# A change to a kernel

A Trainium2 kernel in raw Bass. Each change is traced through the code before it is run; then its result is given, and at the end why.

## The inputs

From the reference program:

~~~python
kernel_name = 'mk_dlrm_tower_d1_rec_r8_ae8f63'
~~~

The reference program's inputs, by name, type and shape:

~~~text
dense_ctx: float32 [512, 16]
ids: int32 [512, 27]
tbl_0: float32 [1000, 128]
tbl_1: float32 [125000, 128]
tbl_2: float32 [12500, 128]
tbl_3: float32 [1000, 128]
tbl_4: float32 [12500, 128]
tbl_5: float32 [1250, 128]
tbl_6: float32 [1000, 128]
tbl_7: float32 [12500, 128]
tbl_8: float32 [1250, 128]
tbl_9: float32 [1000, 128]
tbl_10: float32 [1250, 128]
tbl_11: float32 [1250, 128]
tbl_12: float32 [12500, 128]
tbl_13: float32 [12500, 128]
tbl_14: float32 [1000, 128]
tbl_15: float32 [12500, 128]
tbl_16: float32 [1250, 128]
tbl_17: float32 [1000, 128]
tbl_18: float32 [1250, 128]
tbl_19: float32 [12500, 128]
tbl_20: float32 [1000, 128]
tbl_21: float32 [1000, 128]
tbl_22: float32 [12500, 128]
tbl_23: float32 [1000, 128]
tbl_24: float32 [1000, 128]
tbl_25: float32 [1000, 128]
tbl_26: float32 [1000, 128]
W_top1: float32 [367, 512]
b_top1: float32 [512]
W_top2: float32 [512, 256]
b_top2: float32 [256]
W_top3: float32 [256, 1]
~~~

## The kernel

This version passes the check below.

~~~python
from contextlib import ExitStack
import concourse.bass as bass
from concourse import mybir
F32 = mybir.dt.float32
F16 = mybir.dt.float16
BF16 = mybir.dt.bfloat16
I32 = mybir.dt.int32
U32 = mybir.dt.uint32
ALU = mybir.AluOpType
ACT = mybir.ActivationFunctionType
P = 128
DMA = 16
FEATURES = 27
GROUP = 4
LOOKED_UP = [range(0, 9, 3), range(14, 20, 3)]
GATHERED = [range(1, 13, 3), range(2, 14, 3), range(9, 21, 3), range(13, 25, 3), range(23, 27), range(20, 22)]
FIRST = ["u0", "u1", "u2", "g0", "u3", "g1", "u4", "g2", "g3", "u5", "g4", "u6"]
LAST_LOOK_UP = 3
KEEP_WARM = 12
SIDE = FEATURES - 1
PER_BANK = 16
CHUNKS = 8
def pair_of(i):
    return i * (i - 1) // 2
def span(group):
    return slice(group[0], group[-1] + 1, group.step)
def build(nc, dense_ctx, ids, tables, W_top1, b_top1, W_top2, b_top2, W_top3, y):
    batch, n_dense = dense_ctx.shape
    d = tables[0].shape[1]
    n_in, n_h1 = W_top1.shape
    n_h2 = W_top2.shape[1]
    pairs = pair_of(FEATURES)
    tiles = batch // P
    k1 = [(k, min(P, n_in - k)) for k in range(0, n_in, P)]
    m1, m2 = n_h1 // P, n_h2 // P
    half1 = m1 // 2
    zt_cut = len(k1) - 1
    k_last = k1[-1][1]
    rounds = P // PER_BANK
    half_rounds = rounds // 2
    assert m2 == 2 and d == P and n_in == pairs + n_dense
    looked_groups = [*LOOKED_UP, GATHERED[-1]]
    looked = [f for group in looked_groups for f in group]
    gathered = [f for group in GATHERED for f in group]
    n_look = len(looked) - len(GATHERED[-1])
    assert sorted(looked[:n_look] + gathered) == list(range(FEATURES))
    rows = tables[looked[0]].shape[0]
    assert all(tables[f].shape[0] == rows for f in looked) and rows % CHUNKS == 0 and rows <= 2048
    V = rows // CHUNKS
    V16 = V // 16 * 16
    dve_banks = (len(GATHERED) + 1) // 2
    act_banks = len(GATHERED) // 2
    n_tables = len(looked)
    last_group = len(GATHERED) - 1
    group_of = [g for g, group in enumerate(looked_groups) for _ in group]
    place_of = [n for group in looked_groups for n in range(len(group))]
    with ExitStack() as ctx:
        def sb(name, shape, dt=F32):
            return ctx.enter_context(nc.sbuf_tensor(name, shape, dt))
        def ps(name, shape):
            return ctx.enter_context(nc.psum_tensor(name, shape, F32))
        def sem(name):
            return ctx.enter_context(nc.semaphore(name))
        ident = sb("ident", [P, P])
        ident16 = sb("ident16", [P, P], F16)
        vocab_col = sb("vocab_col", [V, CHUNKS], I32)
        vocab = sb("vocab", [V, CHUNKS, P], F16)
        ids_all = sb("ids_all", [P, tiles, FEATURES], I32)
        ids16 = sb("ids16", [P, n_tables, tiles], F16)
        ids_row = sb("ids_row", [V, n_tables, batch], F16)
        onehot = sb("onehot", [V, n_tables, CHUNKS, P], BF16)
        tbl = sb("tbl", [V, n_tables, CHUNKS, d])
        rest = sb("rest", [V, n_tables, CHUNKS, d])
        third = sb("third", [V, n_tables, CHUNKS, d], BF16)
        X = sb("X", [P, 2, len(gathered), d])
        ET = sb("ET", [P, P, FEATURES])
        G = sb("G", [SIDE, SIDE, P])
        Z = sb("Z", [P, n_in])
        ZT = sb("ZT", [P, len(k1), P])
        h1T = sb("h1T", [P, m1, P])
        h2T = sb("h2T", [P, m2, P])
        w1 = sb("w1", [P, len(k1), n_h1])
        w2 = sb("w2", [P, m1, n_h2])
        w3 = sb("w3", [P, m2])
        b1 = sb("b1", [P, m1])
        b2 = sb("b2", [P, m2])
        y_sb = sb("y_sb", [P, tiles])
        ps_x = [ps(f"ps_x{i}", [P, GROUP, P]) for i in range(2)]
        ps_l = [ps(f"ps_l{i}", [P, GROUP, P]) for i in range(2)]
        ps_g = [ps(f"ps_g{i}", [P, GROUP, P]) for i in range(2)]
        ps_m = [ps(f"ps_m{i}", [P, GROUP, P]) for i in range(2)]
        ps_z = ps_m[0][:, :, :].rearrange("p a b -> p (a b)")
        ps_zt = ps_m
        ps_h1 = ps_g
        ps_h2 = ps_m
        ps_y = ps_g[0]
        ps_look = [*ps_l, ps_x[last_group % 2]]
        ps_ids = [*ps_x, *ps_l, *ps_g, ps_m[0]]
        def high(x):
            return x.bitcast(BF16)[:, 1::2]
        ident_zero, ident_ready, ident16_ready = sem("ident_zero"), sem("ident_ready"), sem("ident16_ready")
        numbered, vocab_ready = sem("numbered"), sem("vocab_ready")
        ids_in, ids16_ready = sem("ids_in"), sem("ids16_ready")
        ids_spread = sem("ids_spread")
        row_ready = sem("row_ready")
        tbl_in = [sem(f"tbl_in{k}") for k in range(n_tables)]
        rest_ready, third_ready = sem("rest_ready"), sem("third_ready")
        onehot_ready = sem("onehot_ready")
        looked_up = [sem(f"looked_up{k}") for k in range(n_look)]
        x_in = [[sem(f"x_in{b}{g}") for g in range(len(GATHERED))] for b in range(2)]
        dense_in, w1_in, w2_in, small_in = sem("dense_in"), sem("w1_in"), sem("w2_in"), sem("small_in")
        turned = [sem(f"turned{g}") for g in range(len(GATHERED))]
        et_x = [sem("et_x_dve"), sem("et_x_act")]
        et_l = [sem("et_l_dve"), sem("et_l_act")]
        dots = sem("dots")
        g_dve, g_act = sem("g_dve"), sem("g_act")
        z_laid = sem("z_laid")
        z_kept = sem("z_kept")
        z_turned = sem("z_turned")
        zt_dve, zt_act = sem("zt_dve"), sem("zt_act")
        h1_done = sem("h1_done")
        h1_dve, h1_act = sem("h1_dve"), sem("h1_act")
        h2_done = sem("h2_done")
        h2_dve, h2_act = sem("h2_dve"), sem("h2_act")
        y_done, y_kept, y_out = sem("y_done"), sem("y_kept"), sem("y_out")
        dense_tiles = dense_ctx.rearrange("(p t) c -> t p c", t=tiles)
        block = ctx.enter_context(nc.Block())
        @block.sync
        def _(sp):
            sp.dma_start(ids_all[:, :, :], ids.rearrange("(p t) f -> p t f", t=tiles)).then_inc(ids_in, DMA)
            for k, f in enumerate(looked):
                table = tables[f].rearrange("(v c) d -> v (c d)", c=CHUNKS)
                to = tbl[:, k, :, :].rearrange("v c d -> v (c d)")
                sp.dma_start(to[0:V16, :], table[0:V16, :]).then_inc(tbl_in[k], DMA)
                sp.dma_start(to[V16:V, :], table[V16:V, :]).then_inc(tbl_in[k], DMA)
            sp.dma_start(Z[:, pairs:n_in], dense_tiles[0, :, :]).then_inc(dense_in, DMA)
            for c, (k, kn) in enumerate(k1):
                sp.dma_start(w1[0:kn, c, :], W_top1[k:k + kn, :]).then_inc(w1_in, DMA)
            sp.dma_start(w2[:, :, :], W_top2.rearrange("(c p) n -> p c n", p=P)).then_inc(w2_in, DMA)
            with sp.Fori(1, tiles) as t:
                sp.wait_ge(z_turned, t)
                sp.dma_start(Z[:, pairs:n_in], dense_tiles[t, :, :]).then_inc(dense_in, DMA)
            sp.wait_ge(y_kept, tiles)
            sp.dma_start(y.rearrange("(p t) o -> p (t o)", t=tiles), y_sb[:, :]).then_inc(y_out, DMA)
            sp.wait_ge(y_out, DMA)
        @block.gpsimd
        def _(pool):
            pool.memset(ident[:, :], 0.0).then_inc(ident_zero, 1)
            pool.iota(vocab_col[:, :], pattern=[[1, CHUNKS]], base=0, channel_multiplier=CHUNKS).then_inc(numbered, 1)
            pool.wait_ge(ident_zero, 1)
            pool.affine_select(out=ident[:, :], in_=ident[:, :], compare_op=ALU.not_equal, fill=1.0,
                               base=0, pattern=[[-1, P]], channel_multiplier=1).then_inc(ident_ready, 1)
            pool.wait_ge(ids_in, DMA)
            for t in range(tiles):
                q = 0
                for g, group in enumerate(GATHERED if t else GATHERED[:-1]):
                    if t >= 2:
                        pool.wait_ge(turned[g], t - 1)
                    for f in group:
                        pool.indirect_dma_start(
                            out=X[:, t % 2, q, :], out_offset=None, in_=tables[f][:, :],
                            in_offset=bass.IndirectOffsetOnAxis(ap=ids_all[:, t, f:f + 1].bitcast(U32), axis=0),
                        ).then_inc(x_in[t % 2][g], DMA)
                        q += 1
        @block.tensor
        def _(pe):
            def look_up(k, half, t):
                g, n = group_of[k], place_of[k]
                if half == 0:
                    if n == 0 and t:
                        pe.wait_ge(et_l[g], t)
                    if k == n_look:
                        pe.wait_ge(et_x[last_group % 2], last_group // 2)
                    if t == 0:
                        pe.wait_ge(third_ready, k + 1)
                    pe.wait_ge(onehot_ready, (n_tables + (t - 1) * n_look if t else 0) + k + 1)
                for c in range(half * CHUNKS // 2, (half + 1) * CHUNKS // 2):
                    for part, values in enumerate((high(tbl[:, k, c, :]), high(rest[:, k, c, :]), third[:, k, c, :])):
                        last = pe.matmul(ps_look[g][:, n, :], values, onehot[:, k, c, :],
                                         start=(c == 0 and part == 0), stop=(c == CHUNKS - 1 and part == 2))
                if half and k < n_look:
                    last.then_inc(looked_up[k], 1)
                elif half and k == n_tables - 1:
                    last.then_inc(turned[last_group], 1)
            def turn(g, t):
                group = GATHERED[g]
                q = sum(len(x) for x in GATHERED[:g])
                loads = t // 2 + 1 if t % 2 or g < last_group else t // 2
                pe.wait_ge(x_in[t % 2][g], loads * DMA * len(group))
                before = t * (dve_banks, act_banks)[g % 2] + g // 2
                if before:
                    pe.wait_ge(et_x[g % 2], before)
                for n in range(len(group)):
                    last = pe.transpose(ps_x[g % 2][:, n, :], X[:, t % 2, q + n, :], ident[:, :])
                last.then_inc(turned[g], 1)
            def products(t):
                todo = [(k, half) for k in range(n_look) for half in range(2)] if t + 1 < tiles else []
                def look_up_next():
                    if todo:
                        look_up(*todo.pop(0), t + 1)
                    elif t + 1 == tiles:
                        for _ in range(KEEP_WARM):
                            pe.matmul(ps_l[0][:, 0, :], ident16[:, :], ident16[:, :], start=True, stop=True)
                if todo:
                    look_up_next()
                pe.wait_ge(et_x[0], (t + 1) * dve_banks)
                pe.wait_ge(et_x[1], (t + 1) * act_banks)
                pe.wait_ge(et_l[0], t + 1)
                pe.wait_ge(et_l[1], t + 1)
                if t:
                    pe.wait_ge(y_kept, t)
                for r in range(rounds):
                    if r >= 2:
                        pe.wait_ge((g_dve, g_act)[r % 2], t * half_rounds + r // 2)
                    bank = ps_g[r % 2][:, :, :].rearrange("p a b -> p (a b)")
                    for n in range(PER_BANK):
                        p = r * PER_BANK + n
                        last = pe.matmul(bank[0:SIDE, n * SIDE:(n + 1) * SIDE], ET[:, p, 0:SIDE],
                                         ET[:, p, 1:FEATURES], start=True, stop=True)
                    last.then_inc(dots, 1)
                look_up_next()
                pe.wait_ge(g_dve, (t + 1) * half_rounds)
                pe.wait_ge(g_act, (t + 1) * half_rounds)
                for i in range(1, FEATURES):
                    last = pe.transpose(ps_z[:, pair_of(i):pair_of(i + 1)], G[0:i, i - 1, :], ident[0:i, 0:i])
                last.then_inc(z_laid, 1)
                look_up_next()
                pe.wait_ge(z_kept, t + 1)
                pe.wait_ge(dense_in, (t + 1) * DMA)
                for c, (k, kn) in enumerate(k1):
                    bank, slot = (ps_zt[0], c) if c < zt_cut else (ps_zt[1], 0)
                    last = pe.transpose(bank[0:kn, slot, :], Z[:, k:k + kn], ident[:, :])
                last.then_inc(z_turned, 1)
                look_up_next()
                pe.wait_ge(zt_dve, t + 1)
                pe.wait_ge(zt_act, t + 1)
                for m in range(m1):
                    for c, (k, kn) in enumerate(k1):
                        last = pe.matmul(ps_h1[1 - m // half1][:, m % half1, :], w1[0:kn, c, m * P:(m + 1) * P],
                                         ZT[0:kn, c, :], start=(c == 0), stop=(c == len(k1) - 1))
                    if m % half1 == half1 - 1:
                        last.then_inc(h1_done, 1)
                look_up_next()
                for half in range(2):
                    if half == 0:
                        pe.wait_ge(h1_act, (t + 1) * half1)
                    else:
                        pe.wait_ge(h1_dve, (t + 1) * half1)
                    for m in range(m2):
                        for c in range(half * half1, (half + 1) * half1):
                            last = pe.matmul(ps_h2[1 - m][:, 0, :], w2[:, c, m * P:(m + 1) * P], h1T[:, c, :],
                                             start=(c == 0), stop=(c == m1 - 1))
                        if half:
                            last.then_inc(h2_done, 1)
                look_up_next()
                pe.wait_ge(h2_act, t + 1)
                pe.wait_ge(h2_dve, t + 1)
                for c in range(m2):
                    last = pe.matmul(ps_y[:, 0, 0:1], h2T[:, c, :], w3[:, c:c + 1],
                                     start=(c == 0), stop=(c == m2 - 1))
                last.then_inc(y_done, 1)
                look_up_next()
                return todo
            pe.wait_ge(ident16_ready, 1)
            pe.wait_ge(ids16_ready, len(looked_groups))
            for k in range(n_tables):
                for t in range(tiles):
                    last = pe.matmul(ps_ids[k][0:V, t, :], ids16[:, k, t:t + 1].to_broadcast([P, V]), ident16[:, :],
                                     start=True, stop=True)
                last.then_inc(ids_spread, 1)
            pe.wait_ge(row_ready, n_tables)
            pe.wait_ge(ident_ready, 1)
            for step in FIRST:
                if step[0] == "u":
                    look_up(int(step[1:]), 0, 0)
                    look_up(int(step[1:]), 1, 0)
                else:
                    turn(int(step[1:]), 0)
            pe.wait_ge(w1_in, len(k1) * DMA)
            pe.wait_ge(w2_in, DMA)
            pe.wait_ge(small_in, 3 * DMA)
            left = products(0)
            for t in range(1, tiles):
                for g in range(len(GATHERED)):
                    turn(g, t)
                    share = -(-len(left) // (LAST_LOOK_UP - g + 1)) if 1 <= g <= LAST_LOOK_UP else 0
                    for _ in range(share):
                        look_up(*left.pop(0), t)
                left = products(t)
        def et_part(group, bank):
            return ET[:, :, span(group)].rearrange("d p f -> d f p"), bank[:, 0:len(group), :]
        def g_round(r):
            to = G[:, :, r * PER_BANK:(r + 1) * PER_BANK].rearrange("j i p -> j p i")
            bank = ps_g[r % 2][:, :, :].rearrange("p a b -> p (a b)")
            return to, bank[0:SIDE, 0:PER_BANK * SIDE].rearrange("j (p i) -> j p i", i=SIDE)
        @block.vector
        def _(dve):
            def make_onehot(k, t):
                shape = [V, CHUNKS, P]
                mine = ids_row[:, k, bass.ds(t * P, P)].unsqueeze(1).to_broadcast(shape)
                dve.tensor_tensor(onehot[:, k, :, :], mine, vocab[:, :, :], ALU.is_equal).then_inc(onehot_ready, 1)
            def cut(k):
                def flat(x):
                    return x[:, k, :, :].rearrange("v c d -> v (c d)")
                dve.wait_ge(tbl_in[k], 2 * DMA)
                dve.tensor_tensor(flat(rest), flat(tbl), high(flat(tbl)), ALU.subtract).then_inc(rest_ready, 1)
                dve.wait_ge(rest_ready, k + 1)
                dve.tensor_tensor(flat(third), flat(rest), high(flat(rest)), ALU.subtract).then_inc(third_ready, 1)
            def keep_looked_up(t):
                dve.wait_ge(looked_up[len(LOOKED_UP[0]) - 1], t + 1)
                dve.tensor_copy(*et_part(LOOKED_UP[0], ps_l[0])).then_inc(et_l[0], 1)
            def keep_gathered(g, t):
                dve.wait_ge(turned[g], t + 1)
                dve.tensor_copy(*et_part(GATHERED[g], ps_x[0])).then_inc(et_x[0], 1)
            def make_next_first(t):
                dve.wait_ge(looked_up[0], t + 1)
                make_onehot(0, t + 1)
            def products(t, more):
                for r in range(0, rounds, 2):
                    dve.wait_ge(dots, t * rounds + (r + 1))
                    dve.tensor_copy(*g_round(r)).then_inc(g_dve, 1)
                    if more:
                        for k in range(1 + (n_look - 1) * (r // 2) // half_rounds,
                                       1 + (n_look - 1) * (r // 2 + 1) // half_rounds):
                            dve.wait_ge(looked_up[k], t + 1)
                            make_onehot(k, t + 1)
                dve.wait_ge(z_laid, t + 1)
                dve.tensor_copy(Z[:, 0:pairs], ps_z[:, 0:pairs]).then_inc(z_kept, 1)
                dve.wait_ge(z_turned, t + 1)
                dve.tensor_copy(ZT[:, 0:zt_cut, :], ps_zt[0][:, 0:zt_cut, :]).then_inc(zt_dve, 1)
                dve.wait_ge(h1_done, t * 2 + 2)
                for m in range(half1, m1):
                    dve.tensor_scalar(h1T[:, m, :], ps_h1[0][:, m - half1, :], b1[:, m:m + 1], 0.0, ALU.add, ALU.max) \
                       .then_inc(h1_dve, 1)
                dve.wait_ge(h2_done, t * m2 + 2)
                dve.tensor_scalar(h2T[:, 1, :], ps_h2[0][:, 0, :], b2[:, 1:2], 0.0, ALU.add, ALU.max) \
                   .then_inc(h2_dve, 1)
                if more:
                    keep_looked_up(t + 1)
                dve.wait_ge(y_done, t + 1)
                dve.tensor_copy(y_sb[:, bass.ds(t, 1)], ps_y[:, 0, 0:1]).then_inc(y_kept, 1)
            dve.wait_ge(ids_in, DMA)
            k = 0
            for group in looked_groups:
                dve.tensor_copy(ids16[:, k:k + len(group), :],
                                ids_all[:, :, span(group)].rearrange("p t f -> p f t")).then_inc(ids16_ready, 1)
                k += len(group)
            dve.wait_ge(ident_ready, 1)
            dve.tensor_copy(ident16[:, :], ident[:, :]).then_inc(ident16_ready, 1)
            dve.wait_ge(vocab_ready, 1)
            for k in range(n_tables):
                cut(k)
                dve.wait_ge(row_ready, k + 1)
                make_onehot(k, 0)
            make_next_first(0)
            dve.wait_ge(small_in, 3 * DMA)
            products(0, True)
            with dve.Fori(1, tiles - 1) as t:
                keep_gathered(0, t)
                make_next_first(t)
                for g in range(2, len(GATHERED), 2):
                    keep_gathered(g, t)
                products(t, True)
            for g in range(0, len(GATHERED), 2):
                keep_gathered(g, tiles - 1)
            products(tiles - 1, False)
        @block.scalar
        def _(act):
            def keep_looked_up(g, t):
                act.wait_ge(looked_up[len(LOOKED_UP[0]) - 1 if g == 0 else n_look - 1], t + 1)
                act.copy(*et_part(LOOKED_UP[g], ps_l[g])).then_inc(et_l[g], 1)
            def keep_gathered(g, t):
                act.wait_ge(turned[g], t + 1)
                act.copy(*et_part(GATHERED[g], ps_x[g % 2])).then_inc(et_x[g % 2], 1)
            def products(t):
                for r in range(1, rounds, 2):
                    act.wait_ge(dots, t * rounds + (r + 1))
                    act.copy(*g_round(r)).then_inc(g_act, 1)
                act.wait_ge(z_turned, t + 1)
                act.copy(ZT[0:k_last, zt_cut, :], ps_zt[1][0:k_last, 0, :]).then_inc(zt_act, 1)
                act.wait_ge(h1_done, t * 2 + 1)
                for m in range(half1):
                    act.activation(h1T[:, m, :], ps_h1[1][:, m, :], ACT.Relu, bias=b1[:, m:m + 1]).then_inc(h1_act, 1)
                act.wait_ge(h2_done, t * m2 + 1)
                act.activation(h2T[:, 0, :], ps_h2[1][:, 0, :], ACT.Relu, bias=b2[:, 0:1]).then_inc(h2_act, 1)
            act.wait_ge(numbered, 1)
            act.copy(vocab[:, :, :], vocab_col[:, :].unsqueeze(2).to_broadcast([V, CHUNKS, P])).then_inc(vocab_ready, 1)
            for k in range(n_tables):
                act.wait_ge(ids_spread, k + 1)
                act.copy(ids_row[:, k, :].rearrange("v (t p) -> v t p", p=P), ps_ids[k][0:V, :, :]) \
                   .then_inc(row_ready, 1)
            with nc.allow_non_contiguous_dma(reason="biases and W_top3, one value per partition"):
                act.dma_start(b1[:, :], b_top1.rearrange("(m p) -> p m", p=P)).then_inc(small_in, DMA)
                act.dma_start(b2[:, :], b_top2.rearrange("(m p) -> p m", p=P)).then_inc(small_in, DMA)
                act.dma_start(w3[:, :], W_top3.rearrange("(m p) o -> p (m o)", p=P)).then_inc(small_in, DMA)
            for step in FIRST:
                n = int(step[1:])
                if step[0] == "g":
                    keep_gathered(n, 0)
                elif n == n_tables - 1:
                    keep_gathered(last_group, 0)
                elif n < n_look and place_of[n] == len(LOOKED_UP[group_of[n]]) - 1:
                    keep_looked_up(group_of[n], 0)
            act.wait_ge(small_in, 3 * DMA)
            products(0)
            with act.Fori(1, tiles) as t:
                for g in range(1, len(GATHERED), 2):
                    keep_gathered(g, t)
                    if g == LAST_LOOK_UP:
                        keep_looked_up(1, t)
                products(t)
def kernel(**inputs):
    import numpy as np
    import concourse.bacc as bacc
    from concourse import mybir
    from concourse.bass_utils import run_bass_kernel_spmd
    nc = bacc.Bacc("TRN2", target_bir_lowering=False, num_devices=1)
    arrays, aps = {}, {}
    for name, value in inputs.items():
        value = np.ascontiguousarray(value)
        arrays[f"in_{name}"] = value
        aps[name] = nc.dram_tensor(f"in_{name}", value.shape, mybir.dt.from_np(value.dtype),
                                   kind="ExternalInput").ap()
    batch = inputs["ids"].shape[0]
    y = nc.dram_tensor("out_y", (batch, 1), mybir.dt.float32, kind="ExternalOutput").ap()
    tables = [aps[f"tbl_{f}"] for f in range(FEATURES)]
    build(nc, aps["dense_ctx"], aps["ids"], tables, aps["W_top1"], aps["b_top1"], aps["W_top2"], aps["b_top2"],
          aps["W_top3"], y)
    result = run_bass_kernel_spmd(nc, [arrays], core_ids=[0])
    return result.results[0]["out_y"]
~~~

## The check

Each version is built for the chip and then run in the instruction-level simulator with its race detector on. The run must end, and the outputs must be finite and agree with the reference within bounds. A version can fail by a data race, a semaphore race, a deadlock, NaN or inf, wrong values, a read of memory that it has not written, or a refusal by the build. The simulator fills memory that was never written with NaN and refuses most reads of bytes that still belong to an earlier tile.

## Change 1, to the kernel above

~~~diff
--- before.py
+++ after.py
@@ -14,9 +14,9 @@
 GROUP = 4
 LOOKED_UP = [range(0, 9, 3), range(14, 20, 3)]
 GATHERED = [range(1, 13, 3), range(2, 14, 3), range(9, 21, 3), range(13, 25, 3), range(23, 27), range(20, 22)]
-FIRST = ["u0", "u1", "u2", "g0", "u3", "g1", "u4", "g2", "g3", "u5", "g4", "u6"]
+FIRST = ["u0", "u1", "u2", "g0", "u3", "g1", "u4", "g2", "g3", "n0", "u5", "g4", "u6"]
 LAST_LOOK_UP = 3
-KEEP_WARM = 12
+KEEP_WARM = 10
 SIDE = FEATURES - 1
 PER_BANK = 16
 CHUNKS = 8
@@ -105,7 +105,7 @@
         row_ready = sem("row_ready")
         tbl_in = [sem(f"tbl_in{k}") for k in range(n_tables)]
         rest_ready, third_ready = sem("rest_ready"), sem("third_ready")
-        onehot_ready = sem("onehot_ready")
+        onehot_ready = [sem(f"onehot_ready{k}") for k in range(n_tables)]
         looked_up = [sem(f"looked_up{k}") for k in range(n_look)]
         x_in = [[sem(f"x_in{b}{g}") for g in range(len(GATHERED))] for b in range(2)]
         dense_in, w1_in, w2_in, small_in = sem("dense_in"), sem("w1_in"), sem("w2_in"), sem("small_in")
@@ -173,7 +173,7 @@
                         pe.wait_ge(et_x[last_group % 2], last_group // 2)
                     if t == 0:
                         pe.wait_ge(third_ready, k + 1)
-                    pe.wait_ge(onehot_ready, (n_tables + (t - 1) * n_look if t else 0) + k + 1)
+                    pe.wait_ge(onehot_ready[k], t + 1)
                 for c in range(half * CHUNKS // 2, (half + 1) * CHUNKS // 2):
                     for part, values in enumerate((high(tbl[:, k, c, :]), high(rest[:, k, c, :]), third[:, k, c, :])):
                         last = pe.matmul(ps_look[g][:, n, :], values, onehot[:, k, c, :],
@@ -194,15 +194,17 @@
                     last = pe.transpose(ps_x[g % 2][:, n, :], X[:, t % 2, q + n, :], ident[:, :])
                 last.then_inc(turned[g], 1)
             def products(t):
-                todo = [(k, half) for k in range(n_look) for half in range(2)] if t + 1 < tiles else []
+                ahead = sum(step[0] == "n" for step in FIRST) if t == 0 else 0
+                todo = [(k, half) for k in range(ahead, n_look) for half in range(2)] if t + 1 < tiles else []
                 def look_up_next():
                     if todo:
                         look_up(*todo.pop(0), t + 1)
-                    elif t + 1 == tiles:
+                def fill_wait():
+                    look_up_next()
+                    if t + 1 == tiles:
                         for _ in range(KEEP_WARM):
                             pe.matmul(ps_l[0][:, 0, :], ident16[:, :], ident16[:, :], start=True, stop=True)
-                if todo:
-                    look_up_next()
+                look_up_next()
                 pe.wait_ge(et_x[0], (t + 1) * dve_banks)
                 pe.wait_ge(et_x[1], (t + 1) * act_banks)
                 pe.wait_ge(et_l[0], t + 1)
@@ -218,20 +220,20 @@
                         last = pe.matmul(bank[0:SIDE, n * SIDE:(n + 1) * SIDE], ET[:, p, 0:SIDE],
                                          ET[:, p, 1:FEATURES], start=True, stop=True)
                     last.then_inc(dots, 1)
-                look_up_next()
+                fill_wait()
                 pe.wait_ge(g_dve, (t + 1) * half_rounds)
                 pe.wait_ge(g_act, (t + 1) * half_rounds)
                 for i in range(1, FEATURES):
                     last = pe.transpose(ps_z[:, pair_of(i):pair_of(i + 1)], G[0:i, i - 1, :], ident[0:i, 0:i])
                 last.then_inc(z_laid, 1)
-                look_up_next()
+                fill_wait()
                 pe.wait_ge(z_kept, t + 1)
                 pe.wait_ge(dense_in, (t + 1) * DMA)
                 for c, (k, kn) in enumerate(k1):
                     bank, slot = (ps_zt[0], c) if c < zt_cut else (ps_zt[1], 0)
                     last = pe.transpose(bank[0:kn, slot, :], Z[:, k:k + kn], ident[:, :])
                 last.then_inc(z_turned, 1)
-                look_up_next()
+                fill_wait()
                 pe.wait_ge(zt_dve, t + 1)
                 pe.wait_ge(zt_act, t + 1)
                 for m in range(m1):
@@ -274,6 +276,9 @@
                 if step[0] == "u":
                     look_up(int(step[1:]), 0, 0)
                     look_up(int(step[1:]), 1, 0)
+                elif step[0] == "n":
+                    look_up(int(step[1:]), 0, 1)
+                    look_up(int(step[1:]), 1, 1)
                 else:
                     turn(int(step[1:]), 0)
             pe.wait_ge(w1_in, len(k1) * DMA)
@@ -298,7 +303,7 @@
             def make_onehot(k, t):
                 shape = [V, CHUNKS, P]
                 mine = ids_row[:, k, bass.ds(t * P, P)].unsqueeze(1).to_broadcast(shape)
-                dve.tensor_tensor(onehot[:, k, :, :], mine, vocab[:, :, :], ALU.is_equal).then_inc(onehot_ready, 1)
+                dve.tensor_tensor(onehot[:, k, :, :], mine, vocab[:, :, :], ALU.is_equal).then_inc(onehot_ready[k], 1)
             def cut(k):
                 def flat(x):
                     return x[:, k, :, :].rearrange("v c d -> v (c d)")
@@ -348,11 +353,14 @@
             dve.wait_ge(ident_ready, 1)
             dve.tensor_copy(ident16[:, :], ident[:, :]).then_inc(ident16_ready, 1)
             dve.wait_ge(vocab_ready, 1)
-            for k in range(n_tables):
-                cut(k)
-                dve.wait_ge(row_ready, k + 1)
-                make_onehot(k, 0)
-            make_next_first(0)
+            for step in FIRST:
+                k = int(step[1:])
+                if step[0] == "u":
+                    cut(k)
+                    dve.wait_ge(row_ready, k + 1)
+                    make_onehot(k, 0)
+                elif step == "n0":
+                    make_next_first(0)
             dve.wait_ge(small_in, 3 * DMA)
             products(0, True)
             with dve.Fori(1, tiles - 1) as t:
~~~

### Trace

1. The diff, hunk by hunk.
   - `FIRST` gains `"n0"` between `"g3"` and `"u5"`; `KEEP_WARM` goes from 12 to 10.
   - `onehot_ready` becomes a list of `n_tables` semaphores.
   - `look_up` waits on `onehot_ready[k]` for `t + 1`.
   - PE `products`: `ahead` shortens `todo` for t = 0; `fill_wait` wraps `look_up_next` with warm-up matmuls into `ps_l[0]`; the opening call loses its `if todo`.
   - The calls after the dots, after `z_laid` and after `z_turned` become `fill_wait()`.
   - The PE loop over `FIRST` issues both halves of `look_up(0, ., 1)` at `"n0"`.
   - `make_onehot` increments `onehot_ready[k]`.
   - The DVE prologue walks `FIRST` and runs `make_next_first(0)` at `"n0"`.

2. Constants. `LOOKED_UP` is 0,3,6 and 14,17, so `n_look` = 5. `GATHERED[-1]` is 20,21, so `n_tables` = 7. `group_of` = 0,0,0,1,1,2,2 and `place_of` = 0,1,2,0,1,0,1. `rounds` = 128/16 = 8 and `half_rounds` = 4. `products(0, True)` and `dve.Fori(1, tiles - 1)` show that `tiles` is above 1, so `todo` for t = 0 is not empty.

3. Does every user of `FIRST` understand `"n0"`? PE has its own branch. DVE compares `step == "n0"`, and `g` steps match neither branch. ACT computes n = 0: it is not `"g"`, not 6, and `place_of[0]` = 0 differs from `len(LOOKED_UP[0]) - 1` = 2, so ACT does nothing. Closed by `elif n < n_look and place_of[n] == len(LOOKED_UP[group_of[n]]) - 1`.

4. Do the per-table semaphores count correctly? Each `make_onehot(k, 0)` brings `onehot_ready[k]` to 1, and the next to 2. For k = 5 and 6 only t = 0 is used, waiting for 1. For table 0, the second increment follows `dve.wait_ge(looked_up[0], t + 1)`, so it comes after the PE has finished reading the first onehot. The seven semaphores replace one.

5. Can the prologue block at `"n0"`? DVE order is u0 to u4, n0, u5, u6. At n0 it waits `looked_up[0]` >= 1, incremented by PE in the second half of u0. PE's u0 needs `third_ready` 1 and `onehot_ready[0]` 1, both from DVE's u0, and `row_ready` 7 from ACT, which waits on `ids_spread` from PE's own earlier matmuls. None of these depends on DVE's n0.
   PE at n0 has issued u0 to u4 and g0 to g3. `look_up(0, 0, 1)` waits `et_l[0]` >= 1, which ACT supplies at its u2 step after `looked_up[2]` >= 1, and `onehot_ready[0]` >= 2, supplied by DVE's n0. Both arrive. The two halves finish and `looked_up[0]` becomes 2.

6. Is that early write of PSUM safe? It goes to `ps_l[0][:, 0, :]` with `start` at c = 0. The Trainium skill's PSUM page says a first matmul clears the written bits, not the data, over the whole bank in the quadrants written. Slots 1 and 2 of that bank are closed groups that ACT has already copied, as `et_l[0]` >= 1 establishes. No group is open there, so nothing is lost.

7. PE's u5 after n0 waits `et_x[1]` >= `last_group // 2` = 2, from ACT's copies of g1 and g3, then `third_ready` >= 6 and `onehot_ready[5]` >= 1 from DVE's u5. DVE cuts still run in order 0 to 6, so `rest_ready` and `third_ready` match `k + 1`. The step g4 waits `et_x[0]` >= 2, which ACT gives after g2. The prologue ends on all engines.

8. Now `products(0)` on PE. `ahead` = 1, so `todo` starts at (1,0): (1,0),(1,1),(2,0),(2,1),(3,0),(3,1),(4,0),(4,1). The first statement after the definitions is `look_up_next()`, which runs `look_up(1, 0, 1)`. Here n = `place_of[1]` = 1, so there is no `et_l` wait. t is 1, so there is no `third_ready` wait. What remains is `pe.wait_ge(onehot_ready[1], 2)`.
   Before the change the opening item was (0,0), whose onehot `make_next_first(0)` had made ahead of `products`. The question is who makes table 1's second onehot now.

9. The increments of `onehot_ready[1]`. The prologue's `make_onehot(1, 0)` gives 1. `make_next_first` only handles table 0. The only other maker is DVE `products`, under `if more`, with k in `range(1 + 4 * (r // 2) // 4, 1 + 4 * (r // 2 + 1) // 4)`. For r = 0 this is `range(1, 2)`, so k = 1, and its own wait `looked_up[1]` >= 1 is already met.
   But ahead of it in the same iteration stands `dve.wait_ge(dots, t * rounds + (r + 1))`, that is `dots` >= 1, followed by the copy of round 0.

10. Who raises `dots` to 1? Only PE, at `last.then_inc(dots, 1)` after the sixteen matmuls of round r = 0. In PE program order that loop comes after the opening `look_up_next()`, so after the wait `onehot_ready[1]` >= 2. PE cannot pass the wait to reach it: the wait sits earlier in its own instruction stream. The reorder window the skill gives TensorE only pulls weight loads ahead of matmuls in flight; it does not carry a matmul's semaphore increment past a blocked wait.
    So PE waits for DVE's `make_onehot(1, 1)`, and DVE waits for PE's first `dots`. The cycle is closed.

11. Can any other engine break it? ACT in `products(0)` waits `dots` >= 2 at r = 1 and never touches `onehot_ready`. SP waits `z_turned` >= 1, which PE raises much later. GPSIMD waits `turned` values or finishes; it increments only `x_in` from there on. No engine supplies either missing increment, on any schedule.

12. The remaining places, briefly. Later tiles would have `ahead` = 0, and `(0, 0)` at the start of `products(1)` waits `onehot_ready[0]` >= 3, which DVE's `make_next_first(1)` makes before its own `products`; that pattern is sound. On the last tile the warm matmuls write `ps_l[0]` after `pe.wait_ge(et_l[0], t + 1)`, since `fill_wait` is first called after that line. `ident16` is fp16 in both operands, as before. None of this is reached.

13. Weighing. The early lookup of table 0 itself is ordered, and the accesses before it show no unordered pair. The certain fault is the shift of the opening item in `products(0)` from table 0 to table 1: the wait for `onehot_ready[1]` at 2 precedes the `dots` increment its maker needs. The forecast is that PE and DVE stop in tile 0, with SP and ACT waiting behind them: a deadlock.

Verdict before the run: it deadlocks (chance of passing: 2 in 100).

### Result

The version deadlocked.

~~~text
DeadlockException: Deadlock detected!
simulate(): machine quiescent with 49 timeline(s) still parked — deadlock:
  core 0 I-1982: parked on SemWait { wait: SyncWait { sync_type: semaphore, id: 156, ant_name: Some("dots"), wait_mode: sem_ge_imm, wait_value: Some(1), wait_reg: None }, receive_overhead_ns: 7 }
  core 0 I-2170: parked on SemWait { wait: SyncWait { sync_type: semaphore, id: 156, ant_name: Some("dots"), wait_mode: sem_ge_imm, wait_value: Some(2), wait_reg: None }, receive_overhead_ns: 8 }
[cut]
~~~

## Trying a fix

Step 10 names this cycle. In I-1982 `dots` awaits 1, matching DVE's r = 0 wait; I-2170 awaits 2, matching ACT's. The repair tried here lets PE issue round 0 before table 1's lookup, so the opening call is skipped where `ahead` is nonzero, keeping n0.

~~~diff
--- before.py
+++ after.py
@@ -205,5 +205,6 @@
                         for _ in range(KEEP_WARM):
                             pe.matmul(ps_l[0][:, 0, :], ident16[:, :], ident16[:, :], start=True, stop=True)
-                look_up_next()
+                if not ahead:
+                    look_up_next()
                 pe.wait_ge(et_x[0], (t + 1) * dve_banks)
                 pe.wait_ge(et_x[1], (t + 1) * act_banks)
~~~

In tile 0 item (1,0) now follows the dots, so DVE can make its onehot. Six calls take tables 1 to 3, with (2,1) issued before the h2 matmuls, ahead of DVE's `keep_looked_up(1)`. Two halves remain and are spent at g1 and g2, before ACT needs table 4. Later tiles have `ahead` = 0 and keep their opening call. The main risk is a fault in the later tiles that the deadlock hid; the counts traced show none. Chance of passing: 93 in 100.

The patched version passed the check.

The run confirms that the guard removes the cycle and that the early table 0 lookup and later tiles end with right values; the patched version was not run on a chip. It cures the fault and keeps `"n0"`. It gives up the lookup half that filled PE's wait for the `ET` copies in tile 0. The other place is DVE `products`, where `make_onehot(1, 1)` could precede the first `dots` wait.

## Why change 1 failed

The rule comes from the code: each engine's stream meets its waits in order, so an increment placed behind a wait cannot help to satisfy it. In the passing kernel the opening item was table 0, whose onehot `make_next_first(0)` makes before `products`. The Trainium skill's page on hangs lists unsatisfiable semaphore waits as a cause, so a chip would hang too (not run).

The trace in hindsight. Steps 8 to 10 decided it, and they hold.

Recounted: `half_rounds` is 4, r = 0 gives `range(1, 2)`, `todo` holds 8 halves, and table 1 stands at 1 after the prologue.

The patched version passed with only the opening call guarded. That bears out, in the simulator, the early table 0 lookup of steps 4 to 7 and the later tiles of step 12. The printed lines of the message show only the two waits on `dots`. PE's wait on `onehot_ready[1]` is not among them: it is read from the code, and the patched run, in which only the opening call moved, bears it out.

To carry over. When work is moved into a prologue and its item drops off a queue, check the item that now comes first: its producer must be able to run before the consumer's later increments.
